# A change to a kernel

A Trainium2 kernel in raw Bass. Each change is traced through the code before it is run; then its result is given, and at the end why.

## The inputs

From the reference program:

~~~python
kernel_name = 'mk_seq_preln_d1_jaxref_r4_d938a2'
_drawn_inputs = setup_inputs
def setup_inputs(seed: int=0):
    np.random.seed(seed)
    _w = jnp.asarray
    def _L0_attn_setup():
        import jax, jax.numpy as jnp
        import numpy as np
        H = 1024
        D = H // 4
        key = jax.random.key(seed)
        k1, k2, k3, k4, k5 = jax.random.split(key, 5)
        x = jax.random.normal(k1, (4, 1024, H), dtype=jnp.float32)
        s_in = 1.0 / np.sqrt(H)
        Wqkv = jax.random.normal(k2, (H, 3 * D), dtype=jnp.float32) * s_in
        bqkv = jax.random.normal(k3, (3 * D,), dtype=jnp.float32) * 0.01
        Wo = jax.random.normal(k4, (D, H), dtype=jnp.float32) * (1.0 / np.sqrt(D))
        bo = jax.random.normal(k5, (H,), dtype=jnp.float32) * 0.01
        return {'x': x, 'Wqkv': Wqkv, 'bqkv': bqkv, 'Wo': Wo, 'bo': bo}
    _L0_attn_in = _L0_attn_setup()
    def _L0_ffn_setup():
        import jax, jax.numpy as jnp
        import numpy as np
        HID, INT, LAT, NE, K = (1024, 2048, 512, 8, 2)
        LN_EPS = 1e-05
        def _layernorm(x, gamma, beta):
            mu = jnp.mean(x, axis=-1, keepdims=True)
            var = jnp.var(x, axis=-1, keepdims=True)
            return (x - mu) * jax.lax.rsqrt(var + LN_EPS) * gamma + beta
        key = jax.random.key(seed)
        ks = jax.random.split(key, 8)
        s = lambda d: 1.0 / np.sqrt(d)
        return {'hidden_states': jax.random.normal(ks[0], (4, 512, HID), jnp.float32), 'gate_w': jax.random.normal(ks[1], (HID, NE), jnp.float32) * s(HID), 'up_w': jax.random.normal(ks[2], (HID, INT), jnp.float32) * s(HID), 'down_w': jax.random.normal(ks[3], (INT, HID), jnp.float32) * s(INT), 'fc1_w': jax.random.normal(ks[4], (HID, LAT), jnp.float32) * s(HID), 'fc2_w': jax.random.normal(ks[5], (LAT, HID), jnp.float32) * s(LAT), 'expert_w': jax.random.normal(ks[6], (LAT, LAT), jnp.float32), 'ln_gamma': jnp.ones((HID,), jnp.float32), 'ln_beta': jnp.zeros((HID,), jnp.float32)}
    _L0_ffn_in = _L0_ffn_setup()
    _d = {'L0_attn_x': _L0_attn_in['x'], 'L0_attn_Wqkv': _L0_attn_in['Wqkv'], 'L0_attn_bqkv': _L0_attn_in['bqkv'], 'L0_attn_Wo': _L0_attn_in['Wo'], 'L0_attn_bo': _L0_attn_in['bo'], 'L0_ffn_gate_w': _L0_ffn_in['gate_w'], 'L0_ffn_up_w': _L0_ffn_in['up_w'], 'L0_ffn_down_w': _L0_ffn_in['down_w'], 'L0_ffn_fc1_w': _L0_ffn_in['fc1_w'], 'L0_ffn_fc2_w': _L0_ffn_in['fc2_w'], 'L0_ffn_expert_w': _L0_ffn_in['expert_w'], 'L0_ffn_ln_gamma': _L0_ffn_in['ln_gamma'], 'L0_ffn_ln_beta': _L0_ffn_in['ln_beta']}
    _x0 = _d['L0_attn_x']
    _d['L0_attn_x'] = jax.random.normal(jax.random.fold_in(jax.random.key(seed), 1), (2, 2048, 1024), dtype=_x0.dtype)
    del _x0
    return _d
def setup_inputs(seed=0):
    import zlib
    import numpy as np
    out = dict(_drawn_inputs(seed))
    spreads = {'L0_ffn_ln_gamma': (1.0, 0.2), 'L0_ffn_ln_beta': (0.0, 0.1)}
    factors = {'L0_attn_bqkv': 4.043, 'L0_attn_bo': 5.323}
    for name, (base, spread) in spreads.items():
        noise = np.random.default_rng([zlib.crc32(name.encode()), seed]).standard_normal(out[name].shape)
        drawn = base * np.exp(spread * noise) if base else spread * noise
        out[name] = jnp.asarray(drawn.astype(out[name].dtype))
    for name, factor in factors.items():
        out[name] = (out[name] * factor).astype(out[name].dtype)
    return out
~~~

## The kernel

This version passes the check below. Parts that the changes do not touch are left out, as marked.

~~~python
import concourse.bass as bass
from concourse import mybir
from contextlib import ExitStack
F32 = mybir.dt.float32
F16 = mybir.dt.float16
BF16 = mybir.dt.bfloat16
U32 = mybir.dt.uint32
ALU = mybir.AluOpType
ACT = mybir.ActivationFunctionType
AX = mybir.AxisListType
RMAX = bass.bass_isa.ReduceOp.max
HI, LO = 0, 1
PRODUCTS = ((HI, HI), (HI, LO), (LO, HI))
P = 128
BANK = 512
# ... lines 16 to 18 left out
QKV_SHIFT = 16
UP_SHIFT = 24
LAT_SHIFT = 16
PROB_SHIFT = 15
# ... lines 23 to 25 left out
C_BIAS, C_EXP, C_Y, C_SHARED, C_GATE, C_ROUTED, C_SQUARE = range(7)
# ... lines 27 to 29 left out
class Holder:
    def __init__(self, eng, sem):
        self.eng, self.sem = eng, sem
    def __call__(self, sem, value):
        self.eng.wait_ge(sem, value)
        self.eng.sem_inc(self.sem, 1)
class Steps:
    def __init__(self, eng, sem):
        self.eng, self.sem, self.base, self.n = eng, sem, 0, 0
    def done(self, instruction):
        instruction.then_inc(self.sem, 1)
        self.n += 1
    def wait(self):
        self.eng.wait_ge(self.sem, self.base + self.n)
    def hold(self, held):
        held(self.sem, self.base + self.n)
    def link(self, instruction):
        self.done(instruction)
        self.wait()
    def at(self, base):
        self.base, self.n = base, 0
def first_turn(i):
    return isinstance(i, int) and i == 0
def products(nc, out, lhs, rhs, chunks):
    last = None
    for c in range(chunks):
        for n, (a, b) in enumerate(PRODUCTS):
            last = nc.tensor.matmul(out, lhs(a, c), rhs(b, c), start=(c == 0 and n == 0),
                                    stop=(c == chunks - 1 and n == len(PRODUCTS) - 1))
    return last
# ... lines 60 to 68 left out
class Arena:
# ... lines 70 to 72 left out
    def __call__(self, at, shape, dtype):
# ... lines 74 to 77 left out
        assert at % 4 == 0 and at + n * size <= self.SIZE
        v = self.flat[:, at // 4:(at + n * size) // 4]
        v = v if dtype == F32 else v.bitcast(dtype)
        if len(shape) > 1:
            names = "abcdef"[:len(shape)]
            v = v.rearrange(f"p ({' '.join(names)}) -> p {' '.join(names)}", **dict(zip(names, shape)))
        return v
KB = 1024
AT = dict(
    qkv=0,
# ... lines 88 to 94 stand in the diff
    c_c2=16 * KB, c_eT=32 * KB, c_m32=40 * KB,
)
RING_AT = tuple(n * KB for n in (44, 64, 68, 72, 76, 32, 36, 40))
PAIRS_AT = tuple(n * KB for n in (188, 196, 152, 160, 168))
UNITS_AT = tuple(n * KB for n in (104, 108, 112, 116, 28, 184, 80, 84, 88, 92))
BANK_QK, BANK_V = 0, 4
BANK_S, BANK_O, BANK_Y = 0, 4, 5
BANKS_F, BANKS_U, BANK_G, BANKS_R = (7, 0), (0, 1, 2, 3), 7, (6, 7, 0, 1, 2, 3, 4, 5)
def attention_inputs(nc, ctx, dm, dram, keep):
    TOK, S, H, D, TB, TILES = (dm[n] for n in ("TOK", "S", "H", "D", "TB", "TILES"))
    KC = H // P
    NBLK = TOK // TB
    NQK = 2 * D // P
    assert NQK == TILES and H == 2 * BANK and NBLK % 2 == 0 and NBLK >= 4
    place, scales, consts, graw, amall = (keep[n] for n in ("place", "scales", "consts", "graw", "amall"))
    sb = lambda n, s, d: ctx.enter_context(nc.sbuf_tensor("a_" + n, s, d))
    sem = lambda n: ctx.enter_context(nc.semaphore("a_" + n))
    UP_W, REST_W, ROUNDS = 1024, 512, 4
    STEPS = TILES * ROUNDS
    up_d = rows_view(dram["up_w"], STEPS)
    wo_d, fc2_d, exp_d = (rows_view(dram[n], c * ROUNDS) for n, c in (("Wo", 1), ("fc2_w", 2), ("expert_w", 1)))
# ... lines 116 to 123 left out
    QKV = keep["QKV"]
# ... lines 125 to 132 left out
    wo = place(AT["wo"], [2, D // P, H], F16)
# ... lines 134 to 149 left out
    bank, pV = keep["bank"], keep["psum"][:, BANK_V:BANK_V + TILES, 0:D]
    bias_in, gate_in = sem("bias_in"), sem("gate_in")
    wraw_in = [sem(f"wraw_in{n}") for n in range(4)]
    x_in = [sem(f"x_in{t}") for t in range(TILES)]
# ... lines 154 to 164 left out
    w_squared, v_split, wo_in, wo_hi, wo_split, first_scales = (sem(n) for n in (
        "w_squared", "v_split", "wo_in", "wo_hi", "wo_split", "first_scales"))
    x_d = dram["x"].rearrange("(b t p) h -> b t p h", t=TILES, p=P)
# ... lines 168 to 179 left out
    def load_raw(act, n):
        view, at, _ = rest_of(n)
# ... lines 182 to 184 left out
        hold = Holder(sync, held_sp)
# ... lines 186 to 236 left out
    def act_program(act):
# ... lines 238 to 244 left out
        def hi_tile(b, u, t):
# ... lines 246 to 250 left out
            nc.scalar.activation(hn[:, t % 2, HI, :], x[:, t, :], ACT.Copy).then_inc(hn_hi, 1)
        def evac_tile(b, t):
# ... lines 253 to 255 left out
            for dst in (qk32[:, t % 2, :], qkv_block(kind, HI, c, b)):
                nc.scalar.activation(dst, bank(BANK_QK + t), ACT.Identity, bias=bcol[:, t:t + 1],
                                     scale=2.0 ** -QKV_SHIFT).then_inc(qk_free, 1)
# ... lines 259 to 263 left out
        def wo_parts():
            act.wait_ge(first_scales, 1)
# ... lines 266 to 272 left out
        for c in range(2, 4):
            act.wait_ge(wraw_in[c], 16)
            nc.scalar.activation(wsq[:, w_chunk(c), :], wraw[:, w_chunk(c), :], ACT.Square, scale=0.5,
                                 accum_out=part[:, c:c + 1]).then_inc(w_squared, 1)
# ... lines 277 to 285 left out
        def block_body(b, u, last):
# ... lines 287 to 290 left out
            for t in range(TILES):
# ... lines 292 to 304 left out
                if last and t == 0:
                    act.wait_ge(hn_ready, TILES * (NBLK - 1) + D // P)
                    act.dma_start(wo32, dram["Wo"].rearrange("(c p) n -> p c n", p=P)).then_inc(wo_in, 16)
# ... lines 308 to 311 left out
    def evac_v_block(dve, steps, b):
        dve.wait_ge(v_ready, TILES * b + TILES)
        dve.scalar_tensor_tensor(v32, pV, 2.0 ** -QKV_SHIFT,
                                 brow.rearrange("p (a n) -> p a n", a=1).to_broadcast([P, TILES, D]),
                                 ALU.mult, ALU.add).then_inc(v_free, 1)
        dve.wait_ge(v_free, b + 2)
        rows = v32.rearrange("p t n -> p (t n)")
        steps.link(dve.tensor_scalar(v_block(HI, b), rows, 1.0, None, ALU.mult))
        steps.link(dve.tensor_tensor(v_block(LO, b), rows, v_block(HI, b), ALU.subtract))
    def dve_last(dve, steps):
        evac_v_block(dve, steps, NBLK - 1)
        dve.sem_inc(v_split, 1)
    def v_tiles(pe, b, u, tiles):
        for t in tiles:
            products(nc, pV[:, t, :], lambda a, k: hT[:, u, a, k, t * P:(t + 1) * P],
                     lambda a, k: wq[:, a, k, 2 * D:3 * D], KC).then_inc(v_ready, 1)
# ... lines 328 to 334 stand in the diff
        dve.sem_inc(q32_free, 2)
        steps.link(dve.memset(epsc[:], LN_EPS * 2.0 ** (-2 * LN_SHIFT)))
        steps.done(dve.memset(ones[:], 1.0))
        steps.link(dve.memset(part16[:], 0.0))
        def norm_tile(b, t):
            m, r = mv[:, t % 2, :], rstd[:, t % 2:t % 2 + 1]
            dve.wait_ge(x_in[t], 16 * (b + 1))
            for h in range(2):
                steps.done(dve.bn_stats(stats[:, h, :], x[:, t, h * BANK:(h + 1) * BANK]))
# ... lines 344 to 346 left out
            steps.link(dve.reciprocal(r, std[:]))
            dve.tensor_scalar(x[:, t, :], x[:, t, :], m[:, 0:1], r, ALU.subtract, ALU.mult).then_inc(normed, 1)
# ... lines 349 to 368 left out
        dve.tensor_scalar(bcol[:], bcol[:], consts[:, C_BIAS:C_BIAS + 1], None, ALU.mult).then_inc(bias_scaled, 1)
        dve.tensor_scalar(brow, brow, consts[:, C_BIAS:C_BIAS + 1], None, ALU.mult).then_inc(bias_scaled, 1)
# ... lines 371 to 373 left out
        for k in range(KC):
            dve.wait_ge(w_hi, k + 1)
            dve.scalar_tensor_tensor(wq[:, LO, k, :], wraw[:, k, :], scales[:, S_QKV:S_QKV + 1],
                                     wq[:, HI, k, :], ALU.mult, ALU.subtract).then_inc(w_split, 1)
# ... lines 378 to 380 left out
        for t in range(2, TILES):
            dve.wait_ge(hn_hi, t + 1)
            dve.tensor_tensor(hn[:, t % 2, LO, :], x[:, t, :], hn[:, t % 2, HI, :], ALU.subtract).then_inc(hn_ready, 1)
# ... lines 384 to 405 left out
        def wo_scale():
            dve.wait_ge(am_all, 1)
            root_scale(dve, steps, scales[:, S_WO:S_UP + 1], amall[:, S_WO:S_UP + 1])
            dve.sem_inc(first_scales, 1)
            steps.link(dve.tensor_scalar(tmp[:], consts[:, C_BIAS:C_BIAS + 1], scales[:, S_WO:S_WO + 1], None, ALU.mult))
            steps.link(dve.reciprocal(consts[:, C_Y:C_Y + 1], tmp[:]))
        def wo_lows():
            for c in range(D // P):
                dve.wait_ge(wo_hi, c + 1)
                dve.scalar_tensor_tensor(wo[:, LO, c, :], wo32[:, c, :], scales[:, S_WO:S_WO + 1], wo[:, HI, c, :],
                                         ALU.mult, ALU.subtract).then_inc(wo_split, 1)
# ... lines 417 to 439 left out
    def pe_program(pe):
# ... lines 441 to 472 left out
        def block_body(b, u, last=False):
# ... lines 474 to 489 left out
        block_body(NBLK - 1, 1, last=True)
    programs = Programs(sync_program, pool_program, act_program, dve_program, pe_program)
    programs.pe_last, programs.dve_last = pe_last, dve_last
    programs.v_split, programs.wo_split, programs.first_scales = v_split, wo_split, first_scales
    programs.qk_read = lambda c: (qk_free, 2 * (NQK * NBLK + c + 1))
    programs.most_qk, programs.all_qk = (q32_free, 2 + NQK * (NBLK - 1)), (q32_free, 2 + NQK * NBLK)
    programs.v_read = (v_free, 1 + NBLK)
    return programs
def attention(nc, ctx, dm, dram, keep, inputs, mix):
    TOK, S, H, D, NE = (dm[n] for n in ("TOK", "S", "H", "D", "NE"))
    INT, LAT = dm["INT"], dm["LAT"]
    DC, KCH, SB = D // P, S // P, S // BANK
    R = 2 * P
    PAIRS, PER_BATCH = TOK // R, S // R
# ... lines 504 to 510 stand in the diff
    QKV = keep["QKV"]
    wo = place(AT["wo"], [2, DC, H], F16)
    PT = place(AT["PT"], [2, 2, KCH, R], F16)
    p32 = place(AT["p32"], [S], F32)
    pp = place(AT["pp"], [2, 2, S], F16)
    OT = place(AT["OT"], [2, 2, DC, R], F16)
# ... lines 517 to 525 stand in the diff
    amax = keep["amax"]
    dpiece = sb("dpiece", [P, SQUARES], F32)
    mx = sb("mx", [P, 2, SB], F32)
    nm = sb("nm", [P, 1], F32)
    nb = sb("nb", [P, 2], F32)
    rs = sb("rs", [P, 2, SB], F32)
    tot = sb("tot", [P, 1], F32)
    rinv = sb("rinv", [P, 1], F32)
    rp = sb("rp", [P, 1], F32)
    gs = sb("gs", [P, KC, NE], F32)
# ... lines 536 to 542 stand in the diff
    pt_in = [[sem(f"pt_in{u}{t}") for t in range(2)] for u in range(2)]
    x_in = [sem(f"x_in{n}") for n in range(4)]
    x1_out = keep["x1_out"]
    pv_ready, o_free, o_hi, o_split = keep["pv_ready"], sem("o_free"), sem("o_hi"), sem("o_split")
    y_ready, y_free, x1_ready = sem("y_ready"), sem("y_free"), sem("x1_ready")
    dve_steps = sem("dve_steps")
    w_out, raws_squared = keep["w_out"], keep["raws_squared"]
    held_sp = keep["held_sp"]
    x_d = dram["x"].rearrange("(g t p) h -> g t p h", t=2, p=P)
# ... lines 552 to 635 stand in the diff
        act.sem_inc(s_free, SB)
        act.sem_inc(o_free, 1)
        def prep_scale(q):
            c = S_FC2 if q < LAT // P else S_EXP
            return scales[:, c:c + 1]
        def prep_part(q):
            act.wait_ge(prep_in, 16 * (q + 1))
# ... lines 643 to 673 stand in the diff
        dve.sem_inc(o_split, 1)
        dve.sem_inc(y_free, HALVES)
        col = lambda c: scales[:, c:c + 1]
        def prep_low(q):
            c = S_FC2 if q < LAT // P else S_EXP
            dve.wait_ge(prep_hi, q + 1)
            dve.scalar_tensor_tensor(prep[:, LO, :], prep32, col(c), prep[:, HI, :], ALU.mult, ALU.subtract
                                     ).then_inc(prep_lo, 1)
        def last_bounds():
            dve.wait_ge(raws_squared, SQUARES)
            steps.link(dve.tensor_reduce(amax[:, S_DOWN:S_DOWN + 1], dpiece[:, 0:DOWN_SQ], AX.X, ALU.max))
            dve.tensor_reduce(amax[:, S_FC1:S_FC1 + 1], dpiece[:, DOWN_SQ:], AX.X, ALU.max).then_inc(am_part, 1)
# ... lines 686 to 708 left out
            steps.link(dve.tensor_scalar(con(C_ROUTED), con(C_ROUTED), tmp[:], None, ALU.mult))
            inverse(C_SHARED)
            steps.link(dve.tensor_scalar(con(C_SQUARE), con(C_SHARED), con(C_SHARED), None, ALU.mult))
        def late(n, t):
            if (n, t) == (TILES_FIRST, 0):
                last_bounds()
            elif (n, t) == (TILES_FIRST, 1):
                gate_parts()
            elif (n, t) == (TILES_FIRST + 1, 0):
# ... lines 718 to 809 stand in the diff
    KC, JU, JL, LC = H // P, INT // P, LAT // P, LAT // P
    NBLK, HALVES = TOK // TB, H // BANK
    PAIRS = TOK // (2 * P)
    FUSED = LC * HALVES
    CP, LP = JU // 2, JL // 2
    UP = CP + LP
    HT, HALF = TILES // 2, TB // 2
    RING = len(RING_AT)
    PER_M = CP // 2
    PER_U = 4
    U_SLOTS = PER_U * UP
    SLOTS = U_SLOTS + 7 * PER_M
    KH = KC // 2
    assert HALVES == 2 and TILES == 4 and NE == 8 and JL == 4 and KH * P == BANK
    place, consts, scales, gate, bank, psum = (keep[n] for n in ("place", "consts", "scales", "gate", "bank", "psum"))
    pv_ready, x1_out, gate_split, w_out, raws_squared = (keep[n] for n in (
        "pv_ready", "x1_out", "gate_split", "w_out", "raws_squared"))
    RAW_SQUARES = keep["RAW_SQUARES"]
    sb = lambda n, s, d: ctx.enter_context(nc.sbuf_tensor("c_" + n, s, d))
    sem = lambda n: ctx.enter_context(nc.semaphore("c_" + n))
# ... lines 830 to 854 left out
    p32 = place(AT["c_p32"], [2, 4, HALF], F32)
# ... lines 856 to 895 left out
    x_in = [sem(f"x_in{s}") for s in range(2)]
# ... lines 897 to 912 left out
    x1_d = dram["x1"].rearrange("(b t p) h -> b t p h", t=TILES, p=P)
# ... lines 914 to 918 left out
    FIRST_SLOTS = PLAIN_TILES + JU
# ... lines 920 to 929 left out
    STAGE_OF = [0, 1, 2, 3] * 3 + [4, 0, 1, 2, 3, 4]
    UNIT_OF = [0, 1, 2, 3] * (UP // 2) + [4, 5] * (IN_TIME - UP) + [6, 7, 8, 9]
    assert len(STAGE_OF) == FIRST_PAIRS and len(UNIT_OF) == 2 * FIRST_PAIRS
    earlier = lambda table, n: [k for k in range(n) if table[k] == table[n]]
# ... lines 934 to 943 left out
    slot_of = lambda i, n: use_of(i, n) % RING
    moved_up_to = lambda i, n: 16 * (use_of(i, n) // RING + 1)
    def tile(d, b, t):
        return d[bass.ds(b, 1), t].rearrange("a p h -> (a p) h")
    def turns(eng, body):
        with eng.Fori(1, NBLK - 1) as i:
            body(i, False)
        body(NBLK - 1, True)
# ... lines 952 to 1019 left out
        for a, ready in ((HI, hn_hi), (LO, hn_ready)):
# ... lines 1021 to 1024 left out
    def sync_before(sync):
        for t in range(2):
            sync.dma_start(x0[:, t, :], x1_d[0, t]).then_inc(x_in[t], 16)
    def sync_ahead(sync, n):
        hold = Holder(sync, held_sp)
        if n < TILES:
            for a, ready in ((HI, hn_hi), (LO, hn_ready)):
                hold(ready, n + 1)
                sync.dma_start_transpose(hT[:, a, :, n * P:(n + 1) * P], hn0[:, n % 2, a, :]).then_inc(hT_in[n], 16)
        if n < 2:
            sync.dma_start(x0[:, n, :], x1_d[0, n + 2]).then_inc(x_in[n], 16)
        if n == TILES:
            for t in range(TILES):
                hold(hT_in[t], 32)
            hold(w_out, 16 * (LC + LC // 2))
            hold(raws_squared, RAW_SQUARES)
            sync.dma_start(c2, dram["ws_c"].rearrange("k p (a n) -> p k a n", a=2)).then_inc(c2_in, 16)
            for a in (HI, LO):
                for c in range(LC):
                    sync.dma_start_transpose(eT[:, a, :, c * P:(c + 1) * P], ws_e[c // 2, :, a, c % 2, :]
                                             ).then_inc(e_in, 16)
            for p in range(AT_ONCE // 2):
                load_pair(sync, p)
    def sync_end(sync):
        hold = Holder(sync, held_sp)
        hold(pv_ready, PAIRS)
        for p in range(AT_ONCE // 2, 4):
            load_pair(sync, p)
        for p in range(AT_ONCE // 2):
            hold(part_lo, 2 * p + 2)
            store_own(sync, p)
    def sync_program(sync):
        hold = Holder(sync, held_sp)
# ... lines 1058 to 1071 left out
        def refill(i, n):
# ... lines 1073 to 1075 left out
            ahead, end = n + RING, FIRST_SLOTS if first_turn(i) else SLOTS
# ... lines 1077 to 1080 left out
        def first_body():
            rows(1, 0)
            for p in range(FIRST_PAIRS):
# ... lines 1084 to 1089 left out
                for n in range(4, FIRST_PAIRS):
                    before = earlier(STAGE_OF, n)[-1:]
# ... lines 1092 to 1223 left out
    def act_mid(act, n, t):
        if n < TILES and t == 0:
            sqrt_tile(act, n)
    def act_fuse(act):
        act.sem_inc(f_free, 2)
        act.sem_inc(u_free, 2 * JL)
        act.sem_inc(g_free, 1)
        for m in range(FUSED):
            act.wait_ge(f_ready, m + 1)
            act.wait_ge(f_split, m + 1)
            nc.scalar.activation(m32[:, m % 2, :], bank(BANKS_F[m % 2]), ACT.Copy, scale=2.0 ** -FUSE_SHIFT
                                 ).then_inc(f_free, 1)
            if m >= FUSED - AT_ONCE:
                split_hi(act, m - FUSED + AT_ONCE)
# ... lines 1238 to 1375 left out
    def dve_before(dve):
        steps = Steps(dve, dve_steps)
        dve.sem_inc(f_split, 2)
        dve.sem_inc(own_lo, 2)
        dve.sem_inc(sum_lo, 2)
        dve.sem_inc(lat_split, 2)
        dve.sem_inc(rt_added, R_TILES)
        dve.sem_inc(route_ready, 1)
        steps.link(dve.memset(epsc[:, 0:1], LN_EPS * 2.0 ** (-2 * FF_SHIFT)))
        steps.link(dve.memset(epsc[:, 1:2], LN_EPS))
        assert steps.n == BEFORE
    def dve_mid(dve, n, t):
        steps = Steps(dve, dve_steps)
        if n < TILES:
            steps.at(BEFORE + NORM * n + (NORM // 2) * t)
            if t == 0:
                norm_stats(dve, steps, (x_in[n % 2], 16 * (n // 2 + 1)), x0[:, n % 2, :])
            else:
                norm_rows(dve, steps, n)
            assert steps.n == NORM // 2
    def dve_fuse(dve):
        steps = Steps(dve, dve_steps)
        steps.at(BEFORE + NORM * TILES)
        for m in range(FUSED):
            c, h = m // HALVES, slice(m % HALVES * BANK, (m % HALVES + 1) * BANK)
            dve.wait_ge(f_free, m + 3)
            steps.link(dve.tensor_scalar(wlat[:, c, HI, h], m32[:, m % 2, :], 1.0, None, ALU.mult))
            dve.tensor_tensor(wlat[:, c, LO, h], m32[:, m % 2, :], wlat[:, c, HI, h], ALU.subtract).then_inc(f_split, 1)
            if m >= FUSED - AT_ONCE:
                split_lo(dve, m - FUSED + AT_ONCE)
        assert steps.n == FUSED
    def dve_route(dve, steps, i):
        hold = Holder(dve, held_dve)
# ... lines 1409 to 1419 left out
        steps = Steps(dve, dve_steps)
# ... lines 1421 to 1584 left out
    def pe_fuse(pe):
        pe.wait_ge(e_in, 16 * 2 * LC)
        pe.wait_ge(c2_in, 16)
        for m in range(FUSED):
            c, h = m // HALVES, slice(m % HALVES * BANK, (m % HALVES + 1) * BANK)
            pe.wait_ge(f_free, m + 1)
            products(nc, bank(BANKS_F[m % 2]), lambda a, k: eT[:, a, k, c * P:(c + 1) * P],
                     lambda a, k: c2[:, k, a, h], LC).then_inc(f_ready, 1)
    def pe_gate(pe, i):
        if first_turn(i):
            for t in range(TILES):
                pe.wait_ge(hT_in[t], 32)
            pe.wait_ge(gate_split, 1)
            pe.wait_ge(f_free, 2 + FUSED)
        else:
            pe.wait_ge(hS_in, 32 * TILES * i)
            pe.wait_ge(rt_added, R_TILES * i + 2)
        def rows_of(t):
            if first_turn(i):
                return [(k, lambda a, k=k: hT[:, a, k, t * P:(t + 1) * P]) for k in range(KC)]
            cols = slice(t % HT * P, (t % HT + 1) * P)
            parts = ((Y1, 0), (G11, 0), (G22, KH)) if t < HT else ((G11, 0), (G21, KH))
            return [(k + at, lambda a, s=s, k=k: hS[:, a, s, k, cols]) for s, at in parts for k in range(KH)]
        for t in range(TILES):
            rows = rows_of(t)
            for n, (k, lhs) in enumerate(rows):
                nc.tensor.matmul(pG[:, t, :], lhs(HI), gate[:, k, :], start=(n == 0), stop=False)
                mm = nc.tensor.matmul(pG[:, t, 0:NE], lhs(LO), gate[:, k, 0:NE], start=False, stop=(n == len(rows) - 1))
        mm.then_inc(g_ready, 1)
# ... lines 1614 to 1700 left out
    programs.sync_before, programs.sync_ahead, programs.sync_end = sync_before, sync_ahead, sync_end
    programs.act_mid, programs.act_fuse = act_mid, act_fuse
    programs.dve_before, programs.dve_mid, programs.dve_fuse = dve_before, dve_mid, dve_fuse
    programs.pe_fuse, programs.pe_gate = pe_fuse, pe_gate
    return programs
def program(nc, x, Wqkv, bqkv, Wo, bo, gate_w, up_w, down_w, fc1_w, fc2_w, expert_w, ln_gamma, ln_beta, out):
    B, S, H = x.shape
    D, INT, LAT, NE = Wo.shape[0], up_w.shape[1], fc1_w.shape[1], gate_w.shape[1]
    TOK = B * S
    dm = dict(TOK=TOK, S=S, H=H, D=D, INT=INT, LAT=LAT, NE=NE, TB=BANK, TILES=BANK // P)
    dram = dict(
# ... lines 1712 to 1714 left out
        x1=nc.dram_tensor("x1", [TOK, H], F32).ap(),
# ... lines 1716 to 1720 left out
    with ExitStack() as ctx:
        sb = lambda n, s, d: ctx.enter_context(nc.sbuf_tensor(n, s, d))
        sem = lambda n: ctx.enter_context(nc.semaphore(n))
        arena = sb("arena", [P, Arena.SIZE // 4], F32)
        place = Arena(arena)
        psum = ctx.enter_context(nc.psum_tensor("psum", [P, 8, BANK], F32))
# ... lines 1727 to 1734 left out
        inputs = attention_inputs(nc, ctx, dm, dram, keep)
        mix = mixture(nc, ctx, dm, dram, keep)
# ... lines 1737 to 1778 left out
~~~

## The check

Each version is built for the chip and then run in the instruction-level simulator with its race detector on. The run must end, and the outputs must be finite and agree with the reference within bounds. A version can fail by a data race, a semaphore race, a deadlock, NaN or inf, wrong values, a read of memory that it has not written, or a refusal by the build. The simulator fills memory that was never written with NaN and refuses most reads of bytes that still belong to an earlier tile.

## Change 1, to the kernel above

~~~diff
--- before.py
+++ after.py
@@ -88,7 +88,7 @@
     wraw=0, wsq=24 * KB,
     wq=96 * KB, hT=120 * KB, x=152 * KB, hn=168 * KB, v32=184 * KB, qk32=188 * KB, raw=192 * KB,
     OT=96 * KB, o32=100 * KB, xr=104 * KB, PT=120 * KB, pp=152 * KB, p32=168 * KB, wo=176 * KB, bo=184 * KB,
-    wst=188 * KB, wsp=196 * KB,
+    sq32=188 * KB, prep32=196 * KB, prep=200 * KB,
     c_hT=0, c_x0=16 * KB, c_hn0=24 * KB, c_hS=0, c_wlat=48 * KB, c_lat=80 * KB, c_hn=88 * KB, c_x=96 * KB, c_acc=104 * KB,
     c_rS=120 * KB, c_p32=168 * KB, c_gamma=176 * KB, c_beta=180 * KB, c_a32=184 * KB, c_r32=188 * KB,
     c_s32=(200 * KB, 184 * KB), c_xres=(28 * KB, 196 * KB),
@@ -328,7 +328,7 @@
     def pe_last(pe, t):
         if t == 0:
             pe.wait_ge(v_free, NBLK)
-        v_tiles(pe, NBLK - 1, 1, range(2 * t, 2 * t + 2))
+        v_tiles(pe, NBLK - 1, 1, ((0, 1), (2,), (3,))[t])
     def dve_program(dve):
         steps = Steps(dve, dve_steps)
         hold = Holder(dve, held_dve)
@@ -504,7 +504,10 @@
     HALVES = H // BANK
     KC = H // P
     AHEAD, TILES_FIRST = 6, dm["TILES"]
-    assert PAIRS % 2 == 0 and PAIRS - AHEAD >= PER_BATCH + 2 and DC == 2 and HALVES == 2
+    SCORES, PV_LAG, OUT_LAG = 2 * PAIRS, 3, 5
+    MID = SCORES - 2 * AHEAD
+    SQ_FROM, PREP_FROM = 4, 6
+    assert PAIRS % 2 == 0 and MID >= 2 * PER_BATCH + PV_LAG and DC == 2 and HALVES == 2
     place, scales, consts, graw, gate, amall = (keep[n] for n in ("place", "scales", "consts", "graw", "gate", "amall"))
     sb = lambda n, s, d: ctx.enter_context(nc.sbuf_tensor("b_" + n, s, d))
     sem = lambda n: ctx.enter_context(nc.semaphore("b_" + n))
@@ -517,9 +520,9 @@
     o32 = place(AT["o32"], [DC, R], F32)
     xr = place(AT["xr"], [4, H], F32)
     bo = place(AT["bo"], [H], F32)
-    sq32 = place(AT["wst"], [H], F32)
-    prep32 = place(AT["wst"] + 4 * H, [H], F32)
-    prep = place(AT["wsp"], [2, H], F16)
+    sq32 = place(AT["sq32"], [2, H], F32)
+    prep32 = place(AT["prep32"], [H], F32)
+    prep = place(AT["prep"], [2, H], F16)
     DOWN_SQ, FC1_SQ = 16, 4
     PREPS, SQUARES = LAT // P + LAT // (2 * P), DOWN_SQ + FC1_SQ
     assert SQUARES == keep["RAW_SQUARES"]
@@ -536,7 +539,8 @@
     tmp = sb("tmp", [P, 1], F32)
     bank = keep["bank"]
     pO = bank(BANK_O).rearrange("p (d r) -> p d r", d=DC)
-    bo_in, sq_in, prep_in, prep_hi, prep_lo = (sem(n) for n in ("bo_in", "sq_in", "prep_in", "prep_hi", "prep_lo"))
+    bo_in, prep_in, prep_hi, prep_lo = (sem(n) for n in ("bo_in", "prep_in", "prep_hi", "prep_lo"))
+    sq_in = [sem(f"sq_in{n}") for n in range(2)]
     am_part, am_all = keep["am_part"], keep["am_all"]
     s_ready, s_free, nb_ready = sem("s_ready"), keep["s_free"], sem("nb_ready")
     p_hi, p_free = sem("p_hi"), sem("p_free")
@@ -552,84 +556,53 @@
     x1_d = dram["x1"].rearrange("(g t p) h -> g t p h", t=2, p=P)
     def tile(d, g, t):
         return d[bass.ds(g, 1), t].rearrange("a p h -> (a p) h")
-    def turns(eng, body, mid_first=None, after_first=None, after_second=None, before=None, mid=None, ahead=None,
-              between=None, end=None, unrolled=False):
-        nothing = lambda *_: None
-        body(0, 0, True, False, False, mid_first or nothing)
-        (after_first or nothing)()
-        body(1, 1, True, True, False, nothing)
-        (after_second or nothing)()
-        if unrolled:
-            for g in range(2, PAIRS - AHEAD):
-                body(g, g % 2, True, True, True, nothing)
-        else:
-            with eng.Fori(1, (PAIRS - AHEAD) // 2) as gg:
-                for u in range(2):
-                    body(gg * 2 + u, u, True, True, True, nothing)
-        (before or nothing)()
-        for n in range(AHEAD):
-            body(PAIRS - AHEAD + n, n % 2, True, True, True, lambda t: (mid or nothing)(n, t))
-            (ahead or nothing)(n)
-        (between or nothing)()
-        body(PAIRS, 0, False, True, True, nothing)
-        (end or nothing)()
-        body(PAIRS + 1, 1, False, False, True, nothing)
+    def turns(step, fuse, end):
+        for s in range(SCORES):
+            step(s)
+        fuse()
+        for s in range(SCORES, SCORES + PV_LAG):
+            step(s)
+        end()
+        for s in range(SCORES + PV_LAG, SCORES + OUT_LAG):
+            step(s)
     def sync_program(sync):
         hold = Holder(sync, held_sp)
-        def after_first():
-            hold(inputs.v_split, 1)
-            sync.dma_start(bo, dram["bo"].rearrange("(a n) -> a n", a=1).to_broadcast([P, H])).then_inc(bo_in, 16)
         for n in range(4):
             sync.sem_inc(x1_out[n], 16)
-        def body(g, u, score, pv, out, mid):
-            for t in range(2):
-                last, this = 2 * (1 - u) + t, 2 * u + t
-                if score and out and t == 0:
+        def step(s):
+            g, t, v, r = s // 2, s % 2, s - PV_LAG, s - OUT_LAG
+            if s == MID:
+                mix.sync_before(sync)
+            if s < SCORES:
+                if t == 0 and g >= 2:
                     hold(pv_ready, g - 1)
-                if score:
-                    for a, ready, n in ((HI, p_hi, 1), (LO, p_free, 2)):
-                        hold(ready, 2 * g + t + n)
-                        sync.dma_start_transpose(PT[:, u, a, :, t * P:(t + 1) * P], pp[:, t, a, :]
-                                                 ).then_inc(pt_in[u][t], 16)
-                if pv:
-                    hold(x1_out[last], 16 * ((g + 1) // 2))
-                    sync.dma_start(xr[:, last, :], tile(x_d, g - 1, t)).then_inc(x_in[last], 16)
-                if out:
-                    hold(x1_ready, 2 * g + t - 3)
-                    sync.dma_start(tile(x1_d, g - 2, t), xr[:, this, :]).then_inc(x1_out[this], 16)
-        turns(sync, body, after_first=after_first, before=lambda: mix.sync_before(sync),
-              ahead=lambda n: mix.sync_ahead(sync, n),
-              end=lambda: mix.sync_end(sync))
+                for a, ready, n in ((HI, p_hi, 1), (LO, p_free, 2)):
+                    hold(ready, s + n)
+                    sync.dma_start_transpose(PT[:, g % 2, a, :, t * P:(t + 1) * P], pp[:, t, a, :]
+                                             ).then_inc(pt_in[g % 2][t], 16)
+            if r >= 0:
+                hold(x1_ready, r + 1)
+                sync.dma_start(tile(x1_d, r // 2, r % 2), xr[:, r % 4, :]).then_inc(x1_out[r % 4], 16)
+            if 0 <= v < SCORES:
+                hold(x1_out[v % 4], 16 * (v // 4 + 1))
+                sync.dma_start(xr[:, v % 4, :], tile(x_d, v // 2, v % 2)).then_inc(x_in[v % 4], 16)
+            if s == PV_LAG:
+                hold(inputs.v_split, 1)
+                sync.dma_start(bo, dram["bo"].rearrange("(a n) -> a n", a=1).to_broadcast([P, H])).then_inc(bo_in, 16)
+            if MID <= s < SCORES and t == 1:
+                mix.sync_ahead(sync, (s - MID) // 2)
+        turns(step, lambda: None, lambda: mix.sync_end(sync))
         for n in range(4):
             hold(x1_out[n], 16 * (PAIRS // 2 + 1))
     down_d, fc1_d = rows_view(dram["down_w"], DOWN_SQ), rows_view(dram["fc1_w"], FC1_SQ)
     fc2_d = dram["fc2_w"].rearrange("(k p) n -> k p n", p=P)
     exp_d = dram["expert_w"].rearrange("(j c p) n -> j p c n", c=2, p=P)
-    slot_of = lambda g, t: 2 * (g - 2) + t
+    prep_at = lambda s: (s - PREP_FROM) // 2 if PREP_FROM <= s < PREP_FROM + 2 * PREPS and (s - PREP_FROM) % 2 == 0 else None
     def pool_program(pool):
-        def load_square(q):
-            pool.dma_start(sq32, down_d[:, q, :] if q < DOWN_SQ else fc1_d[:, q - DOWN_SQ, :]).then_inc(sq_in, 16)
-        def load_prep(q):
-            if q < LAT // P:
-                pool.dma_start(prep32, fc2_d[q]).then_inc(prep_in, 16)
-            else:
-                pool.dma_start(prep32.rearrange("p (c n) -> p c n", n=LAT), exp_d[q - LAT // P]).then_inc(prep_in, 16)
-        def store_prep(q):
+        for q in range(PREPS):
             dst = dram["ws_c"][q] if q < LAT // P else dram["ws_e"][q - LAT // P]
+            pool.wait_ge(prep_lo, q + 1)
             pool.dma_start(dst.rearrange("p (h n) -> p h n", h=2), prep).then_inc(w_out, 16)
-        pool.wait_ge(*inputs.all_qk)
-        pool.wait_ge(inputs.first_scales, 1)
-        load_square(0)
-        load_prep(0)
-        for q in range(SQUARES):
-            pool.wait_ge(raws_squared, q + 1)
-            if q < SQUARES - 1:
-                load_square(q + 1)
-            if q < PREPS:
-                pool.wait_ge(prep_lo, q + 1)
-                store_prep(q)
-                if q < PREPS - 1:
-                    load_prep(q + 1)
         pool.wait_ge(am_part, 2)
         pool.partition_all_reduce(keep["amall"][:, S_DOWN:S_FC1 + 1], amax[:, S_DOWN:S_FC1 + 1], P, RMAX).then_inc(am_all, 1)
     def act_program(act):
@@ -643,31 +616,53 @@
             if q:
                 act.wait_ge(w_out, 16 * q)
             nc.scalar.activation(prep[:, HI, :], prep32, ACT.Copy, scale=prep_scale(q)).then_inc(prep_hi, 1)
+        def load_prep(q):
+            if q < LAT // P:
+                act.dma_start(prep32, fc2_d[q]).then_inc(prep_in, 16)
+            else:
+                act.dma_start(prep32.rearrange("p (c n) -> p c n", n=LAT), exp_d[q - LAT // P]).then_inc(prep_in, 16)
+        def load_square(q):
+            act.dma_start(sq32[:, q % 2, :], down_d[:, q, :] if q < DOWN_SQ else fc1_d[:, q - DOWN_SQ, :]
+                          ).then_inc(sq_in[q % 2], 16)
         def square(q):
-            act.wait_ge(sq_in, 16 * (q + 1))
-            nc.scalar.activation(sq32, sq32, ACT.Square, accum_out=dpiece[:, q:q + 1]).then_inc(raws_squared, 1)
-        def body(g, u, score, pv, out, mid):
-            for t in range(2):
-                if score:
-                    act.wait_ge(nb_ready, 2 * g + t + 1)
-                    act.wait_ge(p_free, 2 * g + t + 1)
-                    for j in range(SB):
-                        nc.scalar.activation(p32[:, j * BANK:(j + 1) * BANK], bank(BANK_S + j), ACT.Exp,
-                                             bias=nb[:, t:t + 1], scale=consts[:, C_EXP:C_EXP + 1],
-                                             accum_out=rs[:, t, j:j + 1]).then_inc(s_free, 1)
-                    mid(t)
-                    q = slot_of(g, t)
-                    if 0 <= q < PREPS:
-                        prep_part(q)
-                    if 0 <= q < SQUARES:
-                        square(q)
-            if pv:
-                act.wait_ge(pv_ready, g)
-                act.wait_ge(o_split, g)
+            act.wait_ge(sq_in[q % 2], 16 * (q // 2 + 1))
+            nc.scalar.activation(sq32[:, q % 2, :], sq32[:, q % 2, :], ACT.Square, accum_out=dpiece[:, q:q + 1]
+                                 ).then_inc(raws_squared, 1)
+        def step(s):
+            g, t, v = s // 2, s % 2, s - PV_LAG
+            if s < SCORES:
+                act.wait_ge(nb_ready, s + 1)
+                act.wait_ge(p_free, s + 1)
+                for j in range(SB):
+                    nc.scalar.activation(p32[:, j * BANK:(j + 1) * BANK], bank(BANK_S + j), ACT.Exp,
+                                         bias=nb[:, t:t + 1], scale=consts[:, C_EXP:C_EXP + 1],
+                                         accum_out=rs[:, t, j:j + 1]).then_inc(s_free, 1)
+                if s >= MID:
+                    mix.act_mid(act, (s - MID) // 2, t)
+                if s == 2:
+                    act.wait_ge(*inputs.all_qk)
+                    for q in range(2):
+                        load_square(q)
+                    load_prep(0)
+                if prep_at(s) is not None:
+                    prep_part(prep_at(s))
+                elif prep_at(s - 1) is not None and prep_at(s - 1) < PREPS - 1:
+                    act.wait_ge(prep_lo, prep_at(s - 1) + 1)
+                    load_prep(prep_at(s - 1) + 1)
+                q = s - SQ_FROM
+                if 0 <= q < SQUARES:
+                    square(q)
+                    if q + 2 < SQUARES:
+                        act.wait_ge(raws_squared, q + 1)
+                        load_square(q + 2)
+            if 0 < v < SCORES and v % 2 == 1:
+                p = v // 2
+                act.wait_ge(pv_ready, p + 1)
+                act.wait_ge(o_split, p + 1)
                 nc.scalar.activation(o32, pO, ACT.Copy, scale=2.0 ** -PROB_SHIFT).then_inc(o_free, 1)
-                act.wait_ge(o_free, g + 1)
-                nc.scalar.activation(OT[:, 1 - u, HI, :, :], o32, ACT.Copy).then_inc(o_hi, 1)
-        turns(act, body, mid=lambda n, t: mix.act_mid(act, n, t), between=lambda: mix.act_fuse(act), unrolled=True)
+                act.wait_ge(o_free, p + 2)
+                nc.scalar.activation(OT[:, p % 2, HI, :, :], o32, ACT.Copy).then_inc(o_hi, 1)
+        turns(step, lambda: mix.act_fuse(act), lambda: None)
     def dve_program(dve):
         steps = Steps(dve, dve_steps)
         dve.sem_inc(p_free, 1)
@@ -718,92 +713,102 @@
                 last_scales()
             elif (n, t) == (TILES_FIRST + 1, 1):
                 last_consts()
-        def body(g, u, score, pv, out, mid):
-            for t in range(2):
-                if score:
-                    for j in range(SB):
-                        dve.wait_ge(s_ready, (2 * g + t) * SB + j + 1)
-                        steps.done(dve.tensor_reduce(mx[:, t, j:j + 1], bank(BANK_S + j), AX.X, ALU.max))
-                    steps.wait()
-                    steps.link(dve.tensor_reduce(nm[:], mx[:, t, :], AX.X, ALU.max, negate=True))
-                    dve.tensor_scalar(nb[:, t:t + 1], nm[:], consts[:, C_EXP:C_EXP + 1], None, ALU.mult
-                                      ).then_inc(nb_ready, 1)
-                    mid(t)
-                    dve.wait_ge(s_free, (2 * g + t + 2) * SB)
-                    steps.link(dve.tensor_reduce(tot[:], rs[:, t, :], AX.X, ALU.add))
-                    steps.link(dve.reciprocal(rinv[:], tot[:]))
-                    steps.link(dve.tensor_scalar(rp[:], rinv[:], 2.0 ** PROB_SHIFT, None, ALU.mult))
-                    if not first_turn(g):
-                        dve.wait_ge(pt_in[1 - u][t], 32 * ((g + 1) // 2))
-                    dve.tensor_scalar(pp[:, t, HI, :], p32, rp[:], None, ALU.mult).then_inc(p_hi, 1)
-                    dve.wait_ge(p_hi, 2 * g + t + 1)
-                    dve.scalar_tensor_tensor(pp[:, t, LO, :], p32, rp[:], pp[:, t, HI, :],
-                                             ALU.mult, ALU.subtract).then_inc(p_free, 1)
-                    if 0 <= slot_of(g, t) < PREPS:
-                        prep_low(slot_of(g, t))
-                if out:
-                    row = xr[:, 2 * u + t, :]
-                    dve.wait_ge(x_in[2 * u + t], 16 * (g // 2))
-                    for h in range(HALVES):
-                        half = xr[:, 2 * u + t, h * BANK:(h + 1) * BANK]
-                        dve.wait_ge(y_ready, 4 * g + 2 * t + h - 7)
-                        dve.scalar_tensor_tensor(half, bank(BANK_Y + h), consts[:, C_Y:C_Y + 1], half,
-                                                 ALU.mult, ALU.add).then_inc(y_free, 1)
-                    dve.wait_ge(y_free, 4 * g + 2 * t - 4)
-                    dve.tensor_tensor(row, row, bo, ALU.add).then_inc(x1_ready, 1)
-            if pv:
-                dve.wait_ge(o_hi, g)
-                dve.tensor_tensor(OT[:, 1 - u, LO, :, :], o32, OT[:, 1 - u, HI, :, :], ALU.subtract
+        def step(s):
+            g, t, v, r = s // 2, s % 2, s - PV_LAG, s - OUT_LAG
+            if s == MID:
+                mix.dve_before(dve)
+            if s < SCORES:
+                for j in range(SB):
+                    dve.wait_ge(s_ready, s * SB + j + 1)
+                    steps.done(dve.tensor_reduce(mx[:, t, j:j + 1], bank(BANK_S + j), AX.X, ALU.max))
+                steps.wait()
+                steps.link(dve.tensor_reduce(nm[:], mx[:, t, :], AX.X, ALU.max, negate=True))
+                dve.tensor_scalar(nb[:, t:t + 1], nm[:], consts[:, C_EXP:C_EXP + 1], None, ALU.mult
+                                  ).then_inc(nb_ready, 1)
+                if s == 2:
+                    inputs.dve_last(dve, steps)
+                if s >= MID:
+                    mix.dve_mid(dve, (s - MID) // 2, t)
+                    late((s - MID) // 2, t)
+                dve.wait_ge(s_free, (s + 2) * SB)
+                steps.link(dve.tensor_reduce(tot[:], rs[:, t, :], AX.X, ALU.add))
+                steps.link(dve.reciprocal(rinv[:], tot[:]))
+                steps.link(dve.tensor_scalar(rp[:], rinv[:], 2.0 ** PROB_SHIFT, None, ALU.mult))
+                if g:
+                    dve.wait_ge(pt_in[1 - g % 2][t], 32 * ((g + 1) // 2))
+                dve.tensor_scalar(pp[:, t, HI, :], p32, rp[:], None, ALU.mult).then_inc(p_hi, 1)
+                dve.wait_ge(p_hi, s + 1)
+                dve.scalar_tensor_tensor(pp[:, t, LO, :], p32, rp[:], pp[:, t, HI, :],
+                                         ALU.mult, ALU.subtract).then_inc(p_free, 1)
+                if prep_at(s) is not None:
+                    prep_low(prep_at(s))
+            if r >= 0:
+                dve.wait_ge(x_in[r % 4], 16 * (r // 4 + 1))
+                for h in range(HALVES):
+                    half = xr[:, r % 4, h * BANK:(h + 1) * BANK]
+                    dve.wait_ge(y_ready, HALVES * r + h + 1)
+                    dve.scalar_tensor_tensor(half, bank(BANK_Y + h), consts[:, C_Y:C_Y + 1], half,
+                                             ALU.mult, ALU.add).then_inc(y_free, 1)
+            if 0 < v < SCORES and v % 2 == 1:
+                p = v // 2
+                dve.wait_ge(o_hi, p + 1)
+                dve.tensor_tensor(OT[:, p % 2, LO, :, :], o32, OT[:, p % 2, HI, :, :], ALU.subtract
                                   ).then_inc(o_split, 1)
-        def mid(n, t):
-            mix.dve_mid(dve, n, t)
-            late(n, t)
-        turns(dve, body, after_first=lambda: inputs.dve_last(dve, steps), after_second=lambda: dve.wait_ge(bo_in, 16),
-              before=lambda: mix.dve_before(dve), mid=mid, between=lambda: mix.dve_fuse(dve), unrolled=True)
+            if r >= 0:
+                row = xr[:, r % 4, :]
+                if r == 0:
+                    dve.wait_ge(bo_in, 16)
+                dve.wait_ge(y_free, HALVES * (r + 2))
+                dve.tensor_tensor(row, row, bo, ALU.add).then_inc(x1_ready, 1)
+        turns(step, lambda: mix.dve_fuse(dve), lambda: None)
     def pe_program(pe):
         pe.wait_ge(*inputs.most_qk)
         def scores_of(kind, a, c, batch, col, n):
             return QKV[:, bass.ds(batch, 1), bass.ds(kind * (4 * S) + (2 * a + c) * S + col, n)].rearrange(
                 "p a n -> p (a n)")
-        def body(g, u, score, pv, out, mid):
-            for t in range(2):
-                if score:
-                    for j in range(SB):
-                        if first_turn(g) and t == 0:
-                            pe.wait_ge(*inputs.qk_read(j))
-                        pe.wait_ge(s_free, (2 * g + t) * SB + j + 1)
-                        products(nc, bank(BANK_S + j),
-                                 lambda a, c: scores_of(0, a, c, g // PER_BATCH, (g % PER_BATCH) * R + t * P, P),
-                                 lambda a, c: scores_of(1, a, c, g // PER_BATCH, j * BANK, BANK), DC
-                                 ).then_inc(s_ready, 1)
-                    mid(t)
-                if out:
-                    pe.wait_ge(inputs.wo_split, DC)
-                    pe.wait_ge(o_split, g)
-                    for h in range(HALVES):
-                        pe.wait_ge(y_free, 4 * g + 2 * t + h - 7)
-                        products(nc, bank(BANK_Y + h), lambda a, c: OT[:, u, a, c, t * P:(t + 1) * P],
-                                 lambda a, c: wo[:, a, c, h * BANK:(h + 1) * BANK], DC).then_inc(y_ready, 1)
-                if pv:
-                    if t == 0:
-                        for n in range(2):
-                            pe.wait_ge(pt_in[1 - u][n], 32 * ((g + 1) // 2))
-                        if not out:
-                            pe.wait_ge(*inputs.v_read)
-                        pe.wait_ge(o_free, g)
-                    batch = (g - 1) // PER_BATCH
-                    last = products(nc, pO[:, t, :],
-                                    lambda a, c: QKV[:, bass.ds(batch, 1),
-                                                     8 * S + a * KCH * D + c * D + t * P:
-                                                     8 * S + a * KCH * D + c * D + (t + 1) * P].rearrange(
-                                                         "p a n -> p (a n)"),
-                                    lambda a, c: PT[:, 1 - u, a, c, :], KCH)
-                    if t == DC - 1:
-                        last.then_inc(pv_ready, 1)
-        def after_first():
-            pe.wait_ge(*inputs.all_qk)
-        turns(pe, body, mid_first=lambda t: inputs.pe_last(pe, t), after_first=after_first,
-              between=lambda: mix.pe_fuse(pe), end=lambda: mix.pe_gate(pe, 0), unrolled=True)
+        def step(s):
+            g, t, v, r = s // 2, s % 2, s - PV_LAG, s - OUT_LAG
+            if s == 2:
+                pe.wait_ge(*inputs.all_qk)
+            if s < SCORES:
+                batch = g // PER_BATCH
+                for j in range(SB):
+                    if s == 0:
+                        pe.wait_ge(*inputs.qk_read(j))
+                    pe.wait_ge(s_free, s * SB + j + 1)
+                    products(nc, bank(BANK_S + j),
+                             lambda a, c: scores_of(0, a, c, batch, (g % PER_BATCH) * R + t * P, P),
+                             lambda a, c: scores_of(1, a, c, batch, j * BANK, BANK), DC).then_inc(s_ready, 1)
+                if s < 3:
+                    inputs.pe_last(pe, s)
+            if r >= 0:
+                p = r // 2
+                pe.wait_ge(inputs.wo_split, DC)
+                pe.wait_ge(o_split, p + 2)
+                for h in range(HALVES):
+                    pe.wait_ge(y_free, HALVES * r + h + 1)
+                    products(nc, bank(BANK_Y + h), lambda a, c: OT[:, p % 2, a, c, r % 2 * P:(r % 2 + 1) * P],
+                             lambda a, c: wo[:, a, c, h * BANK:(h + 1) * BANK], DC).then_inc(y_ready, 1)
+            if 0 <= v < SCORES:
+                p, d = v // 2, v % 2
+                if d == 0:
+                    for n in range(2):
+                        pe.wait_ge(pt_in[p % 2][n], 32 * (p // 2 + 1))
+                    if v == 0:
+                        pe.wait_ge(*inputs.v_read)
+                    pe.wait_ge(o_free, p + 1)
+                batch = p // PER_BATCH
+                last = products(nc, pO[:, d, :],
+                                lambda a, c: QKV[:, bass.ds(batch, 1),
+                                                 8 * S + a * KCH * D + c * D + d * P:
+                                                 8 * S + a * KCH * D + c * D + (d + 1) * P].rearrange("p a n -> p (a n)"),
+                                lambda a, c: PT[:, p % 2, a, c, :], KCH)
+                if d == DC - 1:
+                    last.then_inc(pv_ready, 1)
+        def fuse():
+            pe.wait_ge(s_free, (SCORES + 1) * SB)
+            mix.pe_fuse(pe)
+        turns(step, fuse, lambda: mix.pe_gate(pe, 0))
     return Programs(sync_program, pool_program, act_program, dve_program, pe_program)
 def mixture(nc, ctx, dm, dram, keep):
     TOK, S, H, TB, TILES, INT, LAT, NE = (dm[n] for n in ("TOK", "S", "H", "TB", "TILES", "INT", "LAT", "NE"))
~~~

### Trace

1. Hunks in order.
 - `AT`: `wst`/`wsp` become `sq32`=188K, `prep32`=196K, `prep`=200K.
 - `pe_last`: tiles split (0,1),(2),(3) over three calls.
 - Attention sizes: `SCORES`=32, `PV_LAG`=3, `OUT_LAG`=5, `MID`=20.
 - `sq32` gets two buffers, with `sq_in` as two semaphores.
 - `turns` now walks single row tiles.
 - Sync: PT, xr and bo moves are re-indexed.
 - Pool: only the prep stores and the last reduce remain.
 - Act: takes over the loads of `sq32` and `prep32`.
 - DVE: `dve_last` moves into s=2, and the output work is split around the `OT` low part.
 - PE: scores, out and PV per step, with a `s_free` wait before `pe_fuse`.

2. Sizes. S=2048, TOK=4096, D=256, H=1024 give PAIRS=16, PER_BATCH=8, SB=4, KCH=16. The assertion asks MID=20 >= 2*8+3=19, which holds. `sq32` is 188-196K, `prep32` 196-200K, `prep` 200-204K, with no overlap among them. `bo` is 184-188K and `wo` 176-184K. `PAIRS_AT` has 196K and `c_s32` has 200K, so the arena already extends past 200K; its limit line is left out.

3. Do the act loads at s=2 overwrite live bytes? `qk32` (188-192K) is last read before `q32_free` reaches its total, and `act.wait_ge(*inputs.all_qk)` waits for that. `raw` starts at 192K. Pool's `first_scales` wait is gone, but act runs `act.wait_ge(first_scales, 1)` in `wo_parts`, and `wo_split`, which PE waits on, depends on that function's output. The scales follow the reduced maxima of the raw chunks, so act is already ordered behind those reads. The same wait covers the read of `scales` in `prep_part`. The call site and the place of `brow` are in left out lines.

4. V tail. PE at s=0 waits `v_free >= NBLK` and does tiles 0,1; s=1 does tile 2; s=2 does tile 3 after its scores. DVE at s=2 posts `nb_ready`, then waits for all V tiles. Is there a cycle? PE's scores at s=2 need `s_free` up to 12, which is Exp of s=1, needing `nb_ready` 2 and `p_free` 2, both from DVE steps 0 and 1. None needs DVE step 2, so the tail drains.

5. Aliases of the V inputs. `hT[:,1]` and `PT[:,1]` are both 136-152K. Sync writes PT[1] at s=2 only after `hold(p_hi, 3)`; DVE posts that after `dve_last`, which waited on `v_ready`. `wq` (96-120K) lies under `xr`; the first x load is at sync s=3 behind `p_hi` 4. `bo` over `v32` waits for `v_split`. PSUM bank 4 for `pO` waits `inputs.v_read` at v=0, and Y banks 5,6 start later, at s=5. The V block writes to QKV before the last one precede that `v_free` increment; the last block is batch 1, first used at v=16.

6. PT reuse. At s=2g, sync holds `pv_ready >= g-1`, i.e. pair g-2. PE finishes that pair at v=2(g-2)+1, which is s=2g, the same step. PE there needs PT of pair g-2, scores of s, and `o_free` g-1 from act step 2g-2; none depends on sync's step 2g. For s=4: `pv_ready` 1 comes from PE s=4. DVE's `pp` wait is on pair g-1: g=1 gives pt_in[0] 32, g=2 gives pt_in[1] 32, g=3 gives 64, all issued earlier. PE waits 32*(p//2+1): p=0 gives 32, p=2 gives 64, p=15 gives 256, which equals 8 pairs times two transposes of 16.

7. O and OT. `o_free` and `o_split` start at 1. For p=0 act waits pv_ready 1, o_split 1, then `o_free` 2 before reading o32. DVE waits `o_hi` 1 and raises `o_split` to 2; PE's Y for r=0 at s=5 waits p+2=2. For p=15: o_split 16 before o32 is written, 17 before Y. Can act overwrite OT[p%2] while PE reads pair p-2? Act waits `pv_ready` p+1, and PE's program places Y of r=2p-1 before that PV; the Trainium skill's TensorE page says matmuls start and complete in program order. Those reads are finished.

8. Y and xr. PE waits y_free 2r+h+1 and DVE finally 2(r+2): r=0 gives 4 = 2+2, r=31 gives 66 = 2+64. Slot v%4 loads after x1_out 16*(v//4+1): v=4 at s=7 needs 32, from store r=0 issued at s=5. The last total is 16+128=144, matching `16*(PAIRS // 2 + 1)`. The DVE row add comes after both halves by the `y_free` wait.

9. Squares. q=s-4, loads 0 and 1 at s=2, and load q+2 waits `raws_squared` q+1. q=0 waits sq_in[0] 16, q=2 waits 32, q=19 (s=23) waits sq_in[1] 160. The skill's DMA page warns that two in-flight DMAs on one semaphore confuse its count; here each buffer has its own and holds one load at a time.

10. Preps. q=0..5 at s=6,8,...,16. Act casts HI after `prep_in` and `w_out` 16q; DVE makes LO after `prep_hi`; Pool stores after `prep_lo`. Act's s=7 waits `prep_lo` 1 and then reloads `prep32`, whose two readers are both behind that value. DVE's LO in s=6, at the end of the score part, needs only act's s=6. At s=17 `prep_at(16)` is 5, so no further load. `w_out` ends at 96, as `sync_ahead` asks.

11. Middle entry. At s=20 `sync_before` writes 16-24K, inside QKV batch 0 (0-48K). The last reader is pair 7, PE s=18; sync at s=18 held `pv_ready` 8. The x1 tiles it and `sync_ahead` load, r=0..3, were confirmed by the `x1_out` holds of v=4..7. `dve_before` and `mid` keep their places after `nb_ready`. `last_bounds` runs at s=28 against squares ended at s=23; `sync_ahead(4)` is at s=29, where pairs land at 188K and 196K after `raws_squared` 20 and `w_out` 96.

12. Fuse. Bank 0 is shared with scores. `pe.wait_ge(s_free, (SCORES + 1) * SB)` is 132 = 4+128, so every Exp has read it, and DVE's maxima precede `nb_ready`. PE still owes v=29..31, so V at 80-96K and PT[0] stay live; the printed fuse writes are `m32` at 40K and `wlat` from 48K. With LC=4, `wlat` is 16K, ending at 64K, inside batch 1's finished Q/K. Targets of `split_hi`/`split_lo` are in left out lines. Bank 4 is half filled during the fuse, but v=28's group is closed.

13. Tail. `sync_end` follows s=34 and holds `pv_ready` 16, produced by PE s=34. `pe_gate` needs `f_free` 10, already due from act_fuse. Steps 35,36 only do r=30,31; x loads ended at s=34. No cycle appears.

14. Weighing. Every printed counter closes. The riskiest new access is the PT[1] transpose at s=2 over `hT[:,1]`, still read by the late V tile; DVE's `dve_last` before `p_hi` closes it. What remains is the unseen placement of `brow` and the split targets. The forecast is a pass.

Verdict before the run: it passes the check (chance of passing: 82 in 100).

### Result

The version passed the check.

## Why change 1 passed

A near version failed with a data race:

~~~text
PsumBankConflict: PSUM bank conflict (core 0): PE WRITE(psum) and the earlier Activation READ(psum) both use PSUM bank 0, partitions 0-31, and nothing orders them: the earlier instruction is Activation instruction #398 and engine PE is only synchronized with Activation instructions through #397.
Prior Instruction I-4155 : ACT Activation wait:S[b_p_free]>=32 out=[dt.float32@arena_set+43008:[[52224, 128], [1, 512]], dt.float32@b_rs_set+4:[[8, 128], [1, 1]]] in=[dt.float32@psum_set:[[4096, 128], [1, 512]], dt.float32@b_nb_set+1:[[2, 128], [1, 1]], dt.float32@consts_set+1:[[8, 128], [1, 1]], 0] func=ActivationFunctionType.Exp  update:S[s_free]++1
[cut]
~~~

From that version to this one:

~~~diff
--- before.py
+++ after.py
@@ -656,5 +656,5 @@
                         act.wait_ge(raws_squared, q + 1)
                         load_square(q + 2)
-            if v > 0 and v % 2 == 1:
+            if 0 < v < SCORES and v % 2 == 1:
                 p = v // 2
                 act.wait_ge(pv_ready, p + 1)
@@ -750,5 +750,5 @@
                     dve.scalar_tensor_tensor(half, bank(BANK_Y + h), consts[:, C_Y:C_Y + 1], half,
                                              ALU.mult, ALU.add).then_inc(y_free, 1)
-            if v > 0 and v % 2 == 1:
+            if 0 < v < SCORES and v % 2 == 1:
                 p = v // 2
                 dve.wait_ge(o_hi, p + 1)
@@ -806,5 +806,8 @@
                 if d == DC - 1:
                     last.then_inc(pv_ready, 1)
-        turns(step, lambda: mix.pe_fuse(pe), lambda: mix.pe_gate(pe, 0))
+        def fuse():
+            pe.wait_ge(s_free, (SCORES + 1) * SB)
+            mix.pe_fuse(pe)
+        turns(step, fuse, lambda: mix.pe_gate(pe, 0))
     return Programs(sync_program, pool_program, act_program, dve_program, pe_program)
 def mixture(nc, ctx, dm, dram, keep):
~~~

PE's fusion products are where the near version broke. `BANKS_F` is (7, 0), so the second product (m=1) writes bank 0, which the last scores also use. `pe_fuse` waits only for `f_free` 2 there, and `act_fuse` supplies that by `act.sem_inc(f_free, 2)`. The rule, from the PSUM skill page: a bare sequencer increment, with no covering wait or drain before it, does not show that earlier engine instructions have completed.

The near version called `mix.pe_fuse(pe)` directly. Its message names an Exp with `b_p_free` >= 32, `b_rs_set+4` and bank 0: s=31, t=1, j=0. PE's largest earlier `s_free` wait was 31*4+3+1=128, i.e. 4+124, which covers only the Exps through s=30. The PE writer is likely the m=1 product. This version waits for `(SCORES + 1) * SB` = 132 = 4+128, so all four last Exps have completed.

The kernel before the change was protected by `act.wait_ge(o_free, g + 1)`: it stood after the last Exps, behind a later activation on the same in-order engine, and before `act_fuse`. With the new lag, s=31 has v=28, and no such wait falls between them.

The trace in hindsight. The forecast was right. Step 12 decided it: it named bank 0, counted 132 = 4+128, and put DVE's maxima before `nb_ready`. One clause of step 11 is false: `dve_before` is called at the head of step `MID`, before the scores and so before that step's `nb_ready`; only `mid` stands after `nb_ready`. The old kernel also called `dve_before` ahead of the body, so the forecast does not suffer. Step 12's list of live data is short: v=30 and 31 are pair 15, so PT[1] is live with PT[0]. Step 14 ranked the PT[1] transpose as riskiest; the near run shows the bank 0 handover was the one that failed. Doubts resting on left-out lines were the place of `brow` and the call of `wo_parts` (step 3), the pairs landing at 188K and 196K (step 11), and the `split_hi`/`split_lo` targets (step 12). The pass settles them for the simulator only. The chip was not run.

To carry over. When a schedule change moves work between the last read of a PSUM bank and its next owner, check that a wait on increments attached to those reads or to a later compute instruction of the same in-order engine, or an explicit drain, still stands there; a bare `sem_inc` issued after them does not prove that they completed.
